# A change to a kernel

A Trainium2 kernel in raw Bass. Each change is traced through the code before it is run; then its result is given, and at the end why.

## The inputs

The reference program's inputs, by name, type and shape:

~~~text
x: float32 [16, 256, 256]
ctx_1024: float32 [16, 256, 256]
L0_xattn_igate_kernel: float32 [768, 8]
L0_xattn_igate_bias: float32 [8]
L0_xattn_fgate_kernel: float32 [768, 8]
L0_xattn_fgate_bias: float32 [8]
L0_xattn_outnorm_weight: float32 [8, 32]
L0_ffn_w12: float32 [8, 1024, 256]
L0_ffn_w3: float32 [8, 256, 512]
L0_ffn_gate_w: float32 [8, 256]
~~~

## The kernel

This version passes the check below. Parts that the changes do not touch are left out, as marked.

~~~python
from contextlib import ExitStack
import numpy as np
import concourse.bass as bass
from concourse import mybir
ALU = mybir.AluOpType
ACT = mybir.ActivationFunctionType
AX = mybir.AxisListType
F32 = mybir.dt.float32
F32R = mybir.dt.float32r
BF16 = mybir.dt.bfloat16
I32 = mybir.dt.int32
U32 = mybir.dt.uint32
P = 128
B, S, E = 16, 256, 256
NH, DH = 8, 32
NE, HID = 8, 512
TOPK = 2
NC = S // P
NK = E // P
HG = P // DH
NG = NH // HG
DV = DH + 1
N = B * S
NT = N // P
TILES = (N * TOPK + NE * (P - 1)) // P
ROWS = N + P
ROW = E + NE
KH = HID // P
NX = 4
KS = float(DH) ** -0.5
LN_EPS, HEAD_EPS, NORM_EPS = 1e-5, 1e-6, 1e-6
PARTS = 3
MASKED = -1e30
def wait(eng, sem, value):
    if isinstance(value, int) and value <= 0:
        return
    eng.wait_ge(sem, value)
class Steps:
    def __init__(self, eng, sem, base):
        self.eng, self.sem, self.base, self.n = eng, sem, base, 0
    def then(self, ins):
        ins.then_inc(self.sem, 1)
        self.n += 1
        self.eng.wait_ge(self.sem, self.base + self.n)
def build(nc, x, ctx, ctxv, ctxT, gkq, gkk, gkv, ibias, fbias, onw, w12T, w3T, gateT, ident, identb,
          maskT, trib, marks, iota, out):
    qT_dram = nc.dram_tensor("qT_scratch", (B, P, NG, S), F32).ap()
    gate_dram = nc.dram_tensor("gate_scratch", (B, 2 * NH, S), F32).ap()
    negM_dram = nc.dram_tensor("negM_scratch", (PARTS, B * NH, S), BF16).ap()
    g_dram = nc.dram_tensor("g_scratch", (B, PARTS, NH, S), BF16).ap()
    table = nc.dram_tensor("token_table", (ROWS, ROW), F32).ap()
# ... lines 52 to 57 left out
    with ExitStack() as stack:
        def sb(name, shape, dt=F32, on=None):
            return (on or stack).enter_context(nc.sbuf_tensor(name, shape, dt))
        def sem(name):
            return stack.enter_context(nc.semaphore(name))
        bank = [stack.enter_context(nc.psum_tensor(f"bank{i}", [P, 512], F32)) for i in range(8)]
        w12h = sb("w12h", [P, NE, NK, 2 * HID], F32R)
        w12l = sb("w12l", [P, NE, NK, 2 * HID], F32R)
        id_f = sb("id_f", [P, P])
        id_b = sb("id_b", [P, P], BF16)
# ... lines 68 to 71 left out
        etab = sb("etab", [P, TILES], I32)
        index = sb("index", [P, TILES], U32)
        early = ExitStack()
        cols = sb("cols", [P, 4, B * NH], on=early)
        eps = sb("eps", [P, 2], on=early)
        onwb = sb("onwb", [P, NH, DH], on=early)
        mask4 = sb("mask4", [P, HG * P], BF16, on=early)
        wst = [sb(f"wst{i}", [P, HID], on=early) for i in range(2)]
        a = ExitStack()
        gq, gk, gv, gc = (sb(n, [P, NK, 2 * NH], on=a) for n in ("gq", "gk", "gv", "gc"))
        ib, fb = (sb(n, [P, 1], on=a) for n in ("ib", "fb"))
        X1 = [sb(f"x1_{i}", [P, NC, E], on=a) for i in range(4)]
        CT1 = [sb(f"ct1_{i}", [P, NK, S], on=a) for i in range(4)]
        Q1 = [sb(f"q1_{i}", [P, NC, E], on=a) for i in range(2)]
        QT1 = [sb(f"qt1_{i}", [P, NK, S], on=a) for i in range(2)]
        GS1 = [sb(f"gs1_{i}", [2 * NH, S], on=a) for i in range(2)]
        st1 = [sb(f"st1_{i}", [P, NC, 6], on=a) for i in range(4)]
        mv1 = [sb(f"mv1_{i}", [P, NC, 2], on=a) for i in range(4)]
        lnv1 = [sb(f"lnv1_{i}", [P, NC], on=a) for i in range(4)]
        rs1 = [sb(f"rs1_{i}", [P, NC], on=a) for i in range(4)]
        gi, gf, fa, fm, fe, fl, lsg, cs, g, M, negM, mx, zeros = (
            sb(n, [P, S], on=a) for n in ("gi", "gf", "fa", "fm", "fe", "fl", "lsg", "cs", "g_", "M_",
                                          "negM", "mx", "zeros"))
        dcol = sb("dcol", [P, 4, P], on=a)
        parts = sb("parts", [P, 2, PARTS, S], BF16, on=a)
        rest = sb("rest", [P, 2, PARTS - 1, S], on=a)
        zrow = sb("zrow", [P, ROW], on=a)
        a.close()
        m = ExitStack()
        X = [sb(f"x3_{i}", [P, NC, NH, DH], on=m) for i in range(2)]
        KT = [sb(f"kt{i}", [P, NG, S], on=m) for i in range(2)]
        QBD = [sb(f"qbd{i}", [P, NG, HG, S], on=m) for i in range(2)]
        QTB = [sb(f"qtb{i}", [P, NG, P], on=m) for i in range(2)]
        LG = [sb(f"lg{i}", [PARTS * (NH + 1), S], BF16, on=m) for i in range(2)]
        RM = [sb(f"rm{i}", [PARTS * (NH + 1), NH, S], BF16, on=m) for i in range(2)]
        KN = [sb(f"kn{i}", [P, E], on=m) for i in range(2)]
        AUG = [sb(f"aug{i}", [P, NC, NH, DV], on=m) for i in range(2)]
        VW = [sb(f"vw{i}", [P, NH, DV], on=m) for i in range(2)]
        D = [sb(f"d{i}", [P, HG * P], on=m) for i in range(2)]
        C = [sb(f"c{i}", [P, HG * P], on=m) for i in range(2)]
        KVB = [sb(f"kvb{i}", [P, NG, HG, DV], on=m) for i in range(2)]
        TOT = [sb(f"tot{i}", [P, NC * NH, DV], on=m) for i in range(2)]
        X2N = [sb(f"x2n{i}", [P, NC, E], on=m) for i in range(2)]
        X2T = sb("x2t", [P, NC * NK, P], on=m)
        wabs, wmax, wden, rec, mu, var, z, z2, lnz, zp, sc = (
            sb(n, [P, NC * NH], on=m)
            for n in ("wabs", "wmax", "wden", "rec", "mu", "var", "z_", "z2_", "lnz", "zp", "sc"))
        st3 = sb("st3", [P, NC, 6], on=m)
        mv3 = sb("mv3", [P, NC, 2], on=m)
        lnv3 = sb("lnv3", [P, NC], on=m)
        rs3 = sb("rs3", [P, NC], on=m)
        m.close()
        early.close()
        f = ExitStack()
        w3 = sb("w3", [P, NE, KH, E], on=f)
        r = ExitStack()
        SCN = NT * NE
        def rt(name, w, dt=F32):
            return sb(name, [P, w], dt, on=r)
        m1, m2, first, ex, den2, p1, p2, zer = (
            rt(n, NT) for n in ("m1", "m2", "first", "ex", "den2", "p1", "p2", "zer"))
        ta, tb, oh1, oh2, s2, pw, cum, slotS = (
            rt(n, SCN) for n in ("ta", "tb", "oh1", "oh2", "s2", "pw", "cum", "slotS"))
        abf = rt("abf", SCN, BF16)
# ... lines 136 to 139 left out
        OHP = [rt(f"ohp{i}", P, BF16) for i in range(2)]
        OHJ = [rt(f"ohj{i}", 2 * TILES, BF16) for i in range(2)]
# ... lines 142 to 144 left out
        XG = [sb(f"xg{i}", [P, ROW], on=f) for i in range(NX)]
        XH = [sb(f"xh{i}", [P, NK, P], F32R, on=f) for i in range(2)]
        XL = [sb(f"xl{i}", [P, NK, P], F32R, on=f) for i in range(2)]
        SG = [sb(f"sg{i}", [P, HID], on=f) for i in range(2)]
        HD = [sb(f"hd{i}", [P, HID], on=f) for i in range(2)]
        HT = [sb(f"ht{i}", [P, KH, P], on=f) for i in range(2)]
        YS = [sb(f"ys{i}", [P, E], on=f) for i in range(2)]
        PC = [sb(f"pc{i}", [P, 1], on=f) for i in range(NX)]
        IXG = [sb(f"ixg{i}", [P, 1], U32, on=f) for i in range(NX)]
        IXS = [sb(f"ixs{i}", [P, 1], U32, on=f) for i in range(2)]
        f.close()
        def sems(*names):
            return tuple(sem(n) for n in names)
        def two(name):
            return [sem(f"{name}_{i}") for i in range(2)]
# ... lines 160 to 169 left out
        abs_ready, log_ready, g_ready, dcol_ready, cols_psum, cols_ready = sems(
            "abs_ready", "log_ready", "g_ready", "dcol_ready", "cols_psum", "cols_ready")
        wst_in = two("wst_in")
        w_hi, w_lo = sems("w_hi", "w_lo")
        in3, inx, x_out, row_out = two("in3"), two("inx"), two("x_out"), two("row_out")
        zeroed, marks_in, y_done = sems("zeroed", "marks_in", "y_done")
        e_ready, d_ready, s_ready, c_ready = sems("e_ready", "d_ready", "s_ready", "c_ready")
        vw_ready, kv_psum, kvb_ready, pv_group, inter_ready = sems(
            "vw_ready", "kv_psum", "kvb_ready", "pv_group", "inter_ready")
# ... lines 179 to 194 left out
        def gating(eng, step):
            for b in range(4):
                step(b, b)
            with eng.Fori(1, B // 4) as it:
                for x in range(4):
                    step(it * 4 + x, x)
            for b in range(B, B + 2):
                step(b, b % 4)
        def mixing(eng, step):
            for b in range(4):
                step(b, b % 2)
            with eng.Fori(2, B // 2) as it:
                step(it * 2, 0)
                step(it * 2 + 1, 1)
            for b in range(B, B + 3):
                step(b, b % 2)
        def has(b, back):
            return not isinstance(b, int) or 0 <= b - back < B
        def expert_tiles(eng, step):
            for j in range(NX):
                step(j, j)
            with eng.Fori(1, TILES // NX) as it:
                for x in range(NX):
                    step(it * NX + x, x)
            for x in range(NX):
                step(TILES // NX * NX + x, x)
        def stages(j):
            if not isinstance(j, int):
                return True, True, True
            return j < TILES, j + 1 < TILES, j >= 1
        N_CONST = 12
        K1 = 2 * NC
        LOADS3 = 3 + HG + 3
        block = stack.enter_context(nc.Block())
        @block.sync
        def _(sp):
            for dst, src in ((gq, gkq), (gk, gkk), (gv, gkv), (gate_w, gateT)):
                sp.dma_start(dst[:], src.rearrange("p (k g) -> p k g", k=NK)).then_inc(consts_in, 16)
            for dst, src in ((ib, ibias), (fb, fbias), (id_f, ident), (id_b, identb), (mask4, maskT), (io, iota)):
                sp.dma_start(dst[:], src).then_inc(consts_in, 16)
            sp.dma_start(tri[:], trib.rearrange("p (a q) -> p a q", a=2)).then_inc(consts_in, 16)
            sp.dma_start(onwb[:], onw.rearrange("p (h d) -> p h d", h=NH)).then_inc(consts_in, 16)
            def load_w(piece, i):
                wait(sp, w_lo, piece - 1)
                sp.dma_start(wst[i][:], w12T[:, bass.ds(piece * HID, HID)]).then_inc(wst_in[i], 16)
            def load1(b, x):
                if has(b, 0):
                    wait(sp, q_ready, b - 3)
                    sp.dma_start(X1[x][:], x_t[b]).then_inc(x1_in[x], 16)
                    wait(sp, gates_psum, b - 3)
                    sp.dma_start(CT1[x][:], ctxT_t[b]).then_inc(ct1_in[x], 16)
                    load_w(b, x % 2)
            gating(sp, load1)
            sp.wait_ge(zero_rows, 1)
            sp.dma_start(table[N:ROWS, :], zrow[:]).then_inc(zero_out, 16)
            sp.dma_start(out[N:ROWS, :], zrow[:, 0:E]).then_inc(zero_out, 16)
            for i in range(2):
                sp.wait_ge(gate_out[i], 16 * (B // 2))
            for k, dst in enumerate((gi, gf)):
                sp.dma_start(dst[:], gate_dram[:, k * NH:(k + 1) * NH, :]).then_inc(pair_in, 16)
            sp.wait_ge(parts_ready, 2 * PARTS)
            sp.dma_start(negM_dram.rearrange("a q s -> q a s"), parts[:, 0]).then_inc(parts_out, 16)
            for q in range(PARTS):
                sp.dma_start(g_dram[:, q], parts[:, 1, q, :]).then_inc(parts_out, 16)
            sp.wait_ge(parts_out, 16 * (1 + PARTS))
            for i in range(2):
                sp.wait_ge(qT_out[i], 16 * (B // 2))
            sp.wait_ge(zero_out, 32)
            sp.wait_ge(cols_ready, 1)
            sp.wait_ge(zeroed, 1)
            for i in range(2):
                sp.dma_start(LG[i][0:PARTS, :], marks[0:PARTS, 0:S]).then_inc(marks_in, 16)
                sp.dma_start(RM[i][PARTS:PARTS * (NH + 1), :, :],
                             marks[PARTS:PARTS * (NH + 1), :].rearrange("q (h s) -> q h s", h=NH)
                             ).then_inc(marks_in, 16)
            def store(b, i):
                sp.wait_ge(x2n_ready, b + 1)
                sp.dma_start(out_t[b], X[i][:].rearrange("p c h d -> p c (h d)")).then_inc(x_out[i], 16)
                sp.dma_start(table_t[b], X2N[i][:]).then_inc(row_out[i], 16)
            def step(b, i):
                o = 1 - i
                if has(b, 0):
                    wait(sp, inter_ready, b - 1)
                    sp.dma_start(KT[i][:], ctxT_t[b]).then_inc(in3[i], 16)
                    sp.dma_start(AUG[i][:].rearrange("p c h d -> p c (h d)"), ctxv_t[b]).then_inc(in3[i], 16)
                    sp.dma_start(KN[i][:], ctx_t[b, :, 0, :]).then_inc(in3[i], 16)
                    for j in range(HG):
                        sp.dma_start(QBD[i][j * DH:(j + 1) * DH, :, j, :],
                                     qT_dram[b, j * DH:(j + 1) * DH]).then_inc(in3[i], 16)
                    sp.dma_start(QTB[i][:], qT_dram[b, :, :, P:S]).then_inc(in3[i], 16)
                    sp.dma_start(LG[i][PARTS:, :], g_dram[b].rearrange("q h s -> (q h) s")).then_inc(in3[i], 16)
                    sp.dma_start(RM[i][0:PARTS, :, :],
                                 negM_dram[:, bass.ds(b * NH, NH), :]).then_inc(in3[i], 16)
                if has(b, 3):
                    store(b - 3, o)
                if has(b, 1):
                    wait(sp, x_out[o], 8 * (b - 1 - o))
                    sp.dma_start(X[o][:].rearrange("p c h d -> p c (h d)"), x_t[b - 1]).then_inc(inx[o], 16)
                if has(b, 0):
                    load_w(b + B, i)
            mixing(sp, step)
            for i in range(2):
                sp.wait_ge(x_out[i], 16 * (B // 2))
                sp.wait_ge(row_out[i], 16 * (B // 2))
            sp.wait_ge(score_ready, B)
            for e in range(NE):
                sp.dma_start(w3[:, e], w3T[:, e * KH * E:(e + 1) * KH * E].rearrange(
                    "p (k d) -> p k d", k=KH)).then_inc(w3_in, 16)
            sp.wait_ge(probs_ready, 1)
            sp.dma_start(table[0:N, E:ROW].rearrange("(t p) e -> p t e", p=P),
                         pw[:].rearrange("p (t e) -> p t e", e=NE)).then_inc(probs_out, 16)
            sp.wait_ge(w3_in, 16 * NE)
            sp.wait_ge(probs_out, 16)
        @block.scalar
        def _(act):
            def power(out_, log_, in_, column, counter, n, ready):
                nc.scalar.activation(log_, in_, ACT.Ln, bias=eps[:, column:column + 1]).then_inc(counter, 1)
                act.wait_ge(counter, n)
                nc.scalar.activation(out_, log_, ACT.Exp, scale=-0.5).then_inc(ready, 1)
            def high(piece, i, count):
                act.wait_ge(wst_in[i], count)
                nc.scalar.copy(w12h[:].rearrange("p e k h -> p (e k h)")[:, bass.ds(piece * HID, HID)],
                               wst[i][:]).then_inc(w_hi, 1)
            def stage1(b, x):
                i, o = x % 2, 1 - x % 2
                if has(b, 0):
                    act.wait_ge(ln1_steps, K1 * (b + 1))
                    power(rs1[x][:], lnv1[x][:], mv1[x][:, :, 1], 0, ln1_log, b + 1, ln1_rstd)
                if has(b, 1):
                    a_ = b - 1
                    act.wait_ge(qT_psum, a_ + 1)
                    wait(act, gates_psum, a_ - 1)
                    wait(act, qT_out[o], 8 * (a_ - o))
                    nc.scalar.copy(QT1[o][:].rearrange("p k s -> p (k s)"), bank[o][:]).then_inc(qT_ready, 1)
                    act.wait_ge(qT_ready, a_ + 1)
                    act.dma_start(qT_dram[a_], QT1[o][:]).then_inc(qT_out[o], 16)
                if has(b, 2):
                    a_ = b - 2
                    act.wait_ge(gates_psum, a_ + 1)
                    wait(act, gate_out[i], 8 * (a_ - i))
                    nc.scalar.copy(GS1[i][:], bank[2 + i][0:2 * NH, 0:S]).then_inc(gates_ready, 1)
                    act.wait_ge(gates_ready, a_ + 1)
                    act.dma_start(gate_dram[a_], GS1[i][:]).then_inc(gate_out[i], 16)
                if has(b, 0):
                    high(b, i, 8 * (b - i) + 16)
            nc.scalar.preload_act_table_set("natural_log_exp_and_others")
            act.wait_ge(eps_set, 1)
            gating(act, stage1)
            act.wait_ge(pair_in, 32)
            nc.scalar.activation(fa[:], gf[:], ACT.Abs, bias=fb[:, 0:1]).then_inc(abs_ready, 1)
            act.wait_ge(abs_ready, 1)
            nc.scalar.activation(fe[:], fa[:], ACT.Exp, scale=-1.0).then_inc(pair_act, 1)
            act.wait_ge(pair_act, 1)
            nc.scalar.activation(fl[:], fe[:], ACT.Ln, bias=1.0).then_inc(log_ready, 1)
            act.wait_ge(g_ready, 1)
            nc.scalar.activation(dcol[:, 0, :], g[:, 0:P], ACT.Exp, bias=negM[:, P - 1:P])
            nc.scalar.activation(dcol[:, 1, :], negM[:, P:S], ACT.Exp, bias=M[:, P - 1:P])
            nc.scalar.activation(dcol[:, 2:4, :].rearrange("p a s -> p (a s)"), mx[:], ACT.Exp,
                                 scale=-1.0).then_inc(dcol_ready, 1)
            def step(b, i):
                o = 1 - i
                if has(b, 1):
                    act.wait_ge(pv_group, 2 * NG * (b - 1) + NG)
                    wait(act, x2_ready, b - 2)
                    nc.scalar.copy(TOT[o][:, 0:NH, :].rearrange("p h d -> p (h d)"),
                                   bank[4][:, 0:NH * DV]).then_inc(o0_taken, 1)
                def weights(n):
                    if has(b, 0):
                        k = b * 2 * NG + n
                        act.wait_ge(e_ready, k + 1)
                        wait(act, c_ready, k - 1)
                        nc.scalar.activation(D[n % 2][:], bank[n % 2][:], ACT.Exp).then_inc(d_ready, 1)
                weights(0)
                weights(1)
                if has(b, 0):
                    act.wait_ge(kv_psum, b + 1)
                    wait(act, inter_ready, b - 1)
                    for j in range(HG):
                        lo, hi = j * DH, (j + 1) * DH
                        kv = bank[6][lo:hi, 0:NG * HG * DV].rearrange("p (n j d) -> p n j d", n=NG, j=HG)
                        nc.scalar.mul(KVB[i][lo:hi, :, j, :], kv[:, :, j, :], KS).then_inc(kvb_ready, 1)
                weights(2)
                if has(b, 1):
                    act.wait_ge(cen_ready, b)
                    wait(act, row_out[o], 8 * (b - 1 - o))
                    wait(act, x2t_psum, b - 2)
                    nc.scalar.activation(X2N[o][:].rearrange("p c (h d) -> p (c h) d", h=NH),
                                         TOT[o][:, :, 0:DH], ACT.Square).then_inc(sq_ready, 1)
                if has(b, 3):
                    act.wait_ge(x2t_psum, b - 2)
                    wait(act, score_psum, b - 3)
                    nc.scalar.copy(X2T[:].rearrange("p k s -> p (k s)"), bank[7][:]).then_inc(x2t_ready, 1)
                weights(3)
                if has(b, 2):
                    act.wait_ge(late_steps, 2 * NC * (b - 1))
                    power(rs3[:], lnv3[:], mv3[:, :, 1], 0, var3_log, b - 1, rstd3)
                if has(b, 1):
                    act.wait_ge(z_ready, b)
                    power(zp[:], lnz[:], z2[:], 1, z_log, b, zpow_ready)
                if has(b, 0):
                    high(b + B, i, 8 * (b - i) + 16 + 16 * (B // 2))
            mixing(act, step)
# ... lines 397 to 415 left out
            def weigh(j, x):
                act.wait_ge(xg_in[x], (16 // NX) * (j - x) + 16)
                wait(act, ys_ready, j - NX + 1)
                e = act.value_load(etab[0:1, bass.ds(j, 1)], min_val=0, max_val=NE - 1)
                nc.scalar.copy(PC[x][:], XG[x][:, bass.ds(e + E, 1)]).then_inc(pc_ready, 1)
            act.wait_ge(tables, 1)
            act.wait_ge(xt_psum, 1)
# ... lines 423 to 426 left out
        def _(dve):
# ... lines 428 to 434 left out
            def stage1(b, x):
                if has(b, 0):
                    st = Steps(dve, ln1_steps, K1 * b)
                    dve.wait_ge(x1_in[x], 4 * (b - x) + 16)
# ... lines 439 to 443 left out
                    assert st.n == K1
                if has(b, 1):
                    a_, y, o = b - 1, (x - 1) % 4, 1 - x % 2
                    dve.wait_ge(ln1_rstd, a_ + 1)
                    wait(dve, qT_psum, a_ - 1)
                    for c in range(NC):
                        ins = v.tensor_scalar(Q1[o][:, c, :], X1[y][:, c, :], mv1[y][:, c, 0:1],
                                              rs1[y][:, c:c + 1], ALU.subtract, ALU.mult)
                    ins.then_inc(q_ready, 1)
            gating(dve, stage1)
            st = Steps(dve, pair_dve, 1)
            dve.wait_ge(pair_in, 32)
            dve.wait_ge(pair_dve, 1)
            st.then(v.tensor_scalar(fm[:], gf[:], fb[:, 0:1], 0.0, ALU.add, ALU.min))
            dve.wait_ge(log_ready, 1)
            st.then(v.tensor_tensor(lsg[:], fm[:], fl[:], ALU.subtract))
            st.then(v.tensor_tensor_scan(cs[:], lsg[:], zeros[:], 0.0, ALU.add, ALU.add))
            st.then(v.scalar_tensor_tensor(g[:], gi[:], ib[:, 0:1], cs[:], ALU.add, ALU.subtract))
            st.then(v.tensor_tensor_scan(M[:], g[:], g[:], -3.0e38, ALU.max, ALU.max))
            st.then(v.tensor_scalar(negM[:], M[:], -1.0, None, ALU.mult))
            v.tensor_tensor(mx[:], cs[:], M[:], ALU.add).then_inc(g_ready, 1)
            for k, src in enumerate((negM, g)):
                for q in range(PARTS):
                    v.tensor_copy(parts[:, k, q, :], src[:]).then_inc(parts_ready, 1)
                    dve.wait_ge(parts_ready, k * PARTS + q + 1)
                    if q + 1 < PARTS:
                        st.then(v.tensor_tensor(rest[:, k, q, :], src[:], parts[:, k, q, :], ALU.subtract))
                        src = rest[:, k, q, :]
            dve.wait_ge(cols_psum, 1)
            v.tensor_copy(cols[:].rearrange("p a q -> p (a q)"), bank[0][:]).then_inc(cols_ready, 1)
            dve.wait_ge(cols_ready, 1)
            dve.wait_ge(parts_out, 16 * (1 + PARTS))
            for i in range(2):
                dve.wait_ge(qT_out[i], 16 * (B // 2))
            dve.wait_ge(zero_out, 32)
            for i in range(2):
                v.memset(QBD[i][:], 0.0)
                ins = v.memset(KVB[i][:], 0.0)
            ins.then_inc(zeroed, 1)
            K3 = 7
            def heads(t):
                return t[:].unsqueeze(2).broadcast_to([P, NC * NH, DH])
            def step(b, i):
                pb, lb, o = b - 1, b - 2, 1 - i
                main, post, late = has(b, 0), has(b, 1), has(b, 2)
                st = Steps(dve, post_steps, K3 * pb)
                tot_ = TOT[o]
                vals = tot_[:, :, 0:DH]
                def combine(n):
                    if main:
                        k = b * 2 * NG + n
                        dve.wait_ge(s_ready, k + 1)
                        dve.wait_ge(d_ready, k + 1)
                        wait(dve, pv_group, k - 1)
                        v.scalar_tensor_tensor(C[n % 2][:], bank[2 + n % 2][:], KS, D[n % 2][:],
                                               ALU.mult, ALU.mult).then_inc(c_ready, 1)
                combine(0)
                if post:
                    dve.wait_ge(inter_ready, pb + 1)
                    wait(dve, x2_ready, pb - 1)
                    fac = cols[:, 1, bass.ds(pb * NH, NH)].unsqueeze(2).broadcast_to([P, NH, DV])
                    st.then(v.tensor_tensor(tot_[:, NH:, :], bank[7][:, 0:NH * DV].rearrange("p (h d) -> p h d", h=NH),
                                            fac, ALU.mult))
                    v.tensor_tensor(tot_[:, NH:, :], tot_[:, NH:, :],
                                    bank[5][:, 0:NH * DV].rearrange("p (h d) -> p h d", h=NH),
                                    ALU.add).then_inc(o1_taken, 1)
                combine(1)
                if post:
                    dve.wait_ge(o1_taken, pb + 1)
                    dve.wait_ge(o0_taken, pb + 1)
                    sums = tot_[:, :, DH]
                    st.then(v.scalar_tensor_tensor(wabs[:], sums, -1.0, sums, ALU.mult, ALU.max))
                    st.then(v.tensor_tensor(wmax[:].rearrange("p (c h) -> p c h", c=NC),
                                            wabs[:].rearrange("p (c h) -> p c h", c=NC),
                                            cols[:, 2:4, bass.ds(pb * NH, NH)], ALU.max))
                    st.then(v.tensor_scalar(wden[:], wmax[:], NORM_EPS, None, ALU.add))
                    v.reciprocal(rec[:], wden[:])
                    st.then(v.tensor_reduce(mu[:], vals, AX.X, ALU.add))
                    v.scalar_tensor_tensor(vals, heads(mu), -1.0 / DH, vals, ALU.mult, ALU.add
                                           ).then_inc(cen_ready, 1)
                combine(2)
# ... lines 525 to 534 left out
                if post:
                    dve.wait_ge(sq_ready, pb + 1)
                    st.then(v.tensor_reduce(var[:], X2N[o][:].rearrange("p c (h d) -> p (c h) d", h=NH), AX.X, ALU.add))
                    st.then(v.scalar_tensor_tensor(z[:], var[:], 1.0 / DH, rec[:], ALU.mult, ALU.mult))
                    v.tensor_tensor(z2[:], z[:], rec[:], ALU.mult).then_inc(z_ready, 1)
                combine(3)
# ... lines 541 to 547 left out
                if post:
# ... lines 549 to 551 left out
                    assert st.n == K3, st.n
                if has(b, 3):
                    dve.wait_ge(score_psum, b - 2)
                    v.tensor_copy(scores[:, bass.ds((b - 3) * NC, NC), :],
                                  bank[6][:, NH * DV:NH * DV + NC * NE].rearrange("p (c e) -> p c e", c=NC)
                                  ).then_inc(score_ready, 1)
            mixing(dve, step)
            st = Steps(dve, r_steps, 0)
            def te(t):
                return t[:].rearrange("p (t e) -> p t e", e=NE)
            def over_e(t):
                return t[:].unsqueeze(2).broadcast_to([P, NT, NE])
# ... lines 564 to 568 left out
            def argmax(src, best, onehot):
                st.then(v.tensor_reduce(best[:], src, AX.X, ALU.max))
                st.then(v.tensor_tensor(te(ta), src, over_e(best), ALU.is_equal))
                st.then(v.scalar_tensor_tensor(te(tb), te(ta), float(-NE), io_e, ALU.mult, ALU.add))
                st.then(v.tensor_reduce(first[:], te(tb), AX.X, ALU.min))
                st.then(v.tensor_tensor(te(onehot), te(tb), over_e(first), ALU.is_equal))
# ... lines 575 to 616 left out
            def onehot(t, k):
                n = t * TOPK + k
                wait(dve, inverted, n - 1)
                v.tensor_scalar(OHP[k][:], io[:, 0:P], pf[:, bass.ds(n, 1)], None, ALU.is_equal)
                v.tensor_scalar(OHJ[k][:, 0:TILES], io[:, 0:TILES], jf[:, bass.ds(n, 1)], io[:, P:P + 1],
                                ALU.is_equal, ALU.mult)
                v.tensor_scalar(OHJ[k][:, TILES:], io[:, 0:TILES], jf[:, bass.ds(n, 1)], io[:, bass.ds(t + 1, 1)],
                                ALU.is_equal, ALU.mult).then_inc(onehots, 1)
            for k in range(TOPK):
# ... lines 626 to 635 left out
            def low(j, i):
                dve.wait_ge(xh_ready, j + 1)
                wait(dve, up_ready, 2 * (j - 1))
                v.tensor_tensor(XL[i][:].rearrange("p k s -> p (k s)"), bank[4][:, 0:E],
                                XH[i][:].bitcast(F32).rearrange("p k s -> p (k s)"),
                                ALU.subtract).then_inc(xl_ready, 1)
# ... lines 642 to 660 left out
        def _(pool):
            q = nc.gpsimd
            def low(piece, i):
                pool.wait_ge(w_hi, piece + 1)
                at = bass.ds(piece * HID, HID)
                q.tensor_tensor(w12l[:].rearrange("p e k h -> p (e k h)")[:, at], wst[i][:],
                                w12h[:].bitcast(F32).rearrange("p e k h -> p (e k h)")[:, at],
                                ALU.subtract).then_inc(w_lo, 1)
            def stage1(b, x):
                if has(b, 0):
                    low(b, x % 2)
            gating(pool, stage1)
            pool.wait_ge(cols_ready, 1)
            def step(b, i):
                pb, o = b - 2, 1 - i
                if has(b, 0):
                    pool.wait_ge(in3[i], 16 * LOADS3 * ((b - i) // 2 + 1) if isinstance(b, int)
                                 else (b - i) * (8 * LOADS3) + 16 * LOADS3)
                    wait(pool, inter_ready, b - 1)
                    q.tensor_tensor(VW[i][:], AUG[i][:, 0],
                                    cols[:, 0, bass.ds(b * NH, NH)].unsqueeze(2).broadcast_to([P, NH, DV]),
                                    ALU.mult).then_inc(vw_ready, 1)
                if has(b, 2):
                    parts_ = [TOT[i][:, c * NH:(c + 1) * NH, 0:DH] for c in range(NC)]
                    pool.wait_ge(sc_ready, pb + 1)
                    for c in range(NC):
                        ins = q.tensor_tensor(parts_[c], parts_[c], sc[:, c * NH:(c + 1) * NH].unsqueeze(2)
                                              .broadcast_to([P, NH, DH]), ALU.mult).then_inc(mix_steps, 1)
                    for c in range(NC):
                        pool.wait_ge(mix_steps, 2 * NC * pb + c + 1)
                        if c == NC - 1:
                            pool.sem_inc(y_done, 1)
                        q.tensor_tensor(parts_[c], parts_[c], onwb[:], ALU.mult).then_inc(mix_steps, 1)
                    pool.wait_ge(inx[i], 8 * (pb - i) + 16)
                    for c in range(NC):
                        pool.wait_ge(mix_steps, 2 * NC * pb + NC + c + 1)
                        ins = q.tensor_tensor(X[i][:, c], X[i][:, c], parts_[c], ALU.add)
                    ins.then_inc(x2_ready, 1)
                if has(b, 1):
                    low(b - 1 + B, o)
            mixing(pool, step)
            def gather(j, x):
                wait(pool, xt_psum, j - NX + 1)
                wait(pool, pc_ready, j - NX + 1)
                pool.sem_inc(pool_carrier, 1)
                q.tensor_copy(IXG[x][:], index[:, bass.ds(j, 1)]).then_inc(ixg_ready, 1)
                pool.wait_ge(ixg_ready, j + 1)
                pool.sem_inc(pool_carrier, 1)
                q.indirect_dma_start(out=XG[x][:], out_offset=None, in_=table,
                                     in_offset=bass.IndirectOffsetOnAxis(ap=IXG[x][:, 0:1], axis=0)
                                     ).then_inc(xg_in[x], 16)
            def add(j, i):
                wait(pool, y_added, 16 * j)
                pool.sem_inc(pool_carrier, 1)
                q.tensor_copy(IXS[i][:], index[:, bass.ds(j, 1)]).then_inc(ixs_ready, 1)
                pool.wait_ge(ixs_ready, j + 1)
                pool.wait_ge(ys_ready, j + 1)
                pool.sem_inc(pool_carrier, 1)
                q.indirect_dma_start(out=out, out_offset=bass.IndirectOffsetOnAxis(ap=IXS[i][:, 0:1], axis=0),
                                     in_=YS[i][:], in_offset=None, compute_op=ALU.add).then_inc(y_added, 16)
            def expert(j, x):
                if not isinstance(j, int) or j + NX - 1 < TILES:
                    gather(j + NX - 1, (x - 1) % NX)
                if stages(j)[2]:
                    add(j - 1, 1 - x % 2)
# ... lines 726 to 736 left out
        def _(pe):
            mm = nc.tensor.matmul
            pe.wait_ge(consts_in, 16 * N_CONST)
            pe.wait_ge(gc_ready, 1)
            def turn(b, i):
                pe.wait_ge(q_ready, b + 1)
                wait(pe, qT_ready, b - 1)
                for k in range(NK):
                    for c in range(NC):
                        ins = nc.tensor.transpose(bank[i][:, k * S + c * P:k * S + (c + 1) * P],
                                                  Q1[i][:, c, k * P:(k + 1) * P], id_f[:])
                ins.then_inc(qT_psum, 1)
            def gates(b, x):
                pe.wait_ge(qT_ready, b + 1)
                pe.wait_ge(ct1_in[x], 4 * (b - x) + 16)
                wait(pe, gates_ready, b - 1)
                i = x % 2
                o = bank[2 + i][0:2 * NH, 0:S]
                for k in range(NK):
                    mm(o, gq[:, k, :], QT1[i][:, k, :], start=(k == 0), stop=False)
                for k in range(NK):
                    ins = mm(o, gc[:, k, :], CT1[x][:, k, :], start=False, stop=(k == NK - 1))
                ins.then_inc(gates_psum, 1)
            def stage1(b, x):
                if has(b, 1):
                    turn(b - 1, 1 - x % 2)
                if has(b, 2):
                    gates(b - 2, (x - 2) % 4)
            gating(pe, stage1)
            pe.wait_ge(dcol_ready, 1)
            for k in range(4):
                ins = nc.tensor.transpose(bank[0][:, k * P:(k + 1) * P], dcol[:, k, :], id_f[:])
            ins.then_inc(cols_psum, 1)
            pe.wait_ge(cols_ready, 1)
            pe.wait_ge(marks_in, 64)
            def step(b, i):
                main, late, o = has(b, 0), has(b, 3), 1 - i
                def exponents(n):
                    c, hg = n // NG, n % NG
                    k = b * 2 * NG + n
                    wait(pe, d_ready, k - 1)
                    mm(bank[n % 2][:], LG[i][:, c * P:(c + 1) * P],
                       RM[i][:, hg * HG:(hg + 1) * HG, c * P:(c + 1) * P], start=True, stop=False)
                    mm(bank[n % 2][:], id_b[:], mask4[:], start=False, stop=True).then_inc(e_ready, 1)
                    wait(pe, c_ready, k - 1)
                    mm(bank[2 + n % 2][:], KT[i][:, hg, c * P:(c + 1) * P],
                       QBD[i][:, hg, :, c * P:(c + 1) * P], start=True, stop=True).then_inc(s_ready, 1)
                def values(n):
                    c, hg = n // NG, n % NG
                    pe.wait_ge(c_ready, b * 2 * NG + n + 1)
                    if n == 0:
                        wait(pe, o0_taken, b)
                    if n == NG:
                        wait(pe, o1_taken, b)
                    for j in range(HG):
                        h = hg * HG + j
                        ins = mm(bank[4 + c][:, h * DV:(h + 1) * DV], C[n % 2][:, j * P:(j + 1) * P],
                                 AUG[i][:, c, h, :], start=True, stop=True)
                    ins.then_inc(pv_group, 1)
                if main:
                    pe.wait_ge(in3[i], 16 * LOADS3 * ((b - i) // 2 + 1) if isinstance(b, int)
                               else (b - i) * (8 * LOADS3) + 16 * LOADS3)
                    exponents(0)
                    exponents(1)
                    pe.wait_ge(vw_ready, b + 1)
                    wait(pe, score_ready, b - 3)
                    wait(pe, kvb_ready, HG * b)
                    for n in range(NG):
                        ins = mm(bank[6][:, n * HG * DV:(n + 1) * HG * DV], KN[i][:, n * P:(n + 1) * P],
                                 VW[i][:, n * HG:(n + 1) * HG, :], start=True, stop=True)
                    ins.then_inc(kv_psum, 1)
                    values(0)
                    exponents(2)
                if late:
                    pe.wait_ge(x2n_ready, b - 2)
                    pe.wait_ge(o1_taken, min(b, B) if isinstance(b, int) else b)
                    for n in range(NC * NK):
                        ins = nc.tensor.transpose(bank[7][:, n * P:(n + 1) * P],
                                                  X2N[o][:, n // NK, n % NK * P:(n % NK + 1) * P], id_f[:])
                    ins.then_inc(x2t_psum, 1)
                if main:
                    values(1)
                    exponents(3)
                    values(2)
                if late:
                    pe.wait_ge(x2t_ready, b - 2)
                    wait(pe, score_ready, b - 3)
                    if main:
                        pe.wait_ge(kvb_ready, HG * (b + 1))
                    for c in range(NC):
                        at = NH * DV + c * NE
                        for k in range(NK):
                            ins = mm(bank[6][:, at:at + NE], X2T[:, c * NK + k, :], gate_w[:, k, :],
                                     start=(k == 0), stop=(k == NK - 1))
                    ins.then_inc(score_psum, 1)
                if main:
                    values(3)
                    pe.wait_ge(kvb_ready, HG * (b + 1))
                    wait(pe, o1_taken, b)
                    wait(pe, x2t_ready, b - 2)
                    for n in range(NG):
                        ins = mm(bank[7][:, n * HG * DV:(n + 1) * HG * DV], QTB[i][:, n, :],
                                 KVB[i][:, n].rearrange("p j d -> p (j d)"), start=True, stop=True)
                    ins.then_inc(inter_ready, 1)
            mixing(pe, step)
            pe.wait_ge(r_ones, 1)
            mm(bank[0][:, 0:SCN], tri[:, 0, :], abf[:], start=True, stop=True)
            mm(bank[0][:, SCN:2 * SCN], tri[:, 1, :], abf[:], start=True, stop=True).then_inc(r_counts, 1)
            def invert(n, k, start=False, stop=False):
                pe.wait_ge(onehots, n + 1)
                mm(bank[1][:, 0:2 * TILES], OHP[k][:], OHJ[k][:], start=start, stop=stop).then_inc(inverted, 1)
            for k in range(TOPK):
                invert(k, k, start=(k == 0))
            with pe.Fori(1, NT - 1) as t:
                for k in range(TOPK):
                    invert(t * TOPK + k, k)
            for k in range(TOPK):
                invert((NT - 1) * TOPK + k, k, stop=(k == TOPK - 1))
            def rows(j, x):
                pe.wait_ge(xg_in[x], (16 // NX) * (j - x) + 16)
                wait(pe, xl_ready, j)
                for k in range(NK):
                    ins = nc.tensor.transpose(bank[4][:, k * P:(k + 1) * P], XG[x][:, k * P:(k + 1) * P], id_f[:])
                ins.then_inc(xt_psum, 1)
            def expert(j, x):
                i, o = x % 2, 1 - x % 2
                up, ahead, down = stages(j)
                def half_up(half):
                    acc = bank[2 * i + half][:]
                    for k in range(NK):
                        wh = w12h[:, bass.ds(e, 1), k, half * HID:(half + 1) * HID].rearrange("p a h -> p (a h)")
                        wl = w12l[:, bass.ds(e, 1), k, half * HID:(half + 1) * HID].rearrange("p a h -> p (a h)")
                        mm(acc, XH[i][:, k, :], wl, start=(k == 0), stop=False)
                        mm(acc, XL[i][:, k, :], wh, start=False, stop=False)
                        ins = mm(acc, XH[i][:, k, :], wh, start=False, stop=(k == NK - 1))
                    ins.then_inc(up_ready, 1)
                if up:
                    e = pe.value_load(etab[0:1, bass.ds(j, 1)], min_val=0, max_val=NE - 1)
                    pe.wait_ge(xl_ready, j + 1)
                    wait(pe, hd_ready, j - 1)
# ... lines 877 to 887 left out
                if down:
                    ed = pe.value_load(etab[0:1, bass.ds(j - 1, 1)], min_val=0, max_val=NE - 1)
                    pe.wait_ge(ht_ready, j)
                    wait(pe, ys_ready, j - 1)
                    for k in range(KH):
                        ins = mm(bank[6][:, 0:E], HT[o][:, k, :],
                                 w3[:, bass.ds(ed, 1), k, :].rearrange("p a d -> p (a d)"),
                                 start=(k == 0), stop=(k == KH - 1))
                    ins.then_inc(y_psum, 1)
# ... lines 897 to 900 left out
_OUT = (ROWS, E)
def kernel(x, ctx_1024, L0_xattn_igate_kernel, L0_xattn_igate_bias, L0_xattn_fgate_kernel,
# ... lines 903 to 915 left out
    marks[PARTS:] = np.tile(np.repeat(np.eye(NH), S, axis=1), (PARTS, 1))
    ins = {
        "x": a["x"].reshape(N, E),
        "ctx": ctx2,
        "ctxv": np.concatenate([ctx2.reshape(N, NH, DH), np.ones((N, NH, 1), np.float32)], axis=2).reshape(N, NH * DV),
        "ctxT": ctx2.T,
        "gkq": gk[0], "gkk": gk[1], "gkv": gk[2],
        "ibias": np.tile(a["ib"], B)[:, None],
        "fbias": np.tile(a["fb"], B)[:, None],
        "onw": np.broadcast_to(a["onw"].reshape(1, E), (P, E)),
        "w12T": a["w12"].transpose(2, 0, 1).reshape(NK, P, NE, 2 * HID).transpose(1, 2, 0, 3).reshape(P, -1),
        "w3T": a["w3"].transpose(2, 0, 1).reshape(KH, P, NE, E).transpose(1, 2, 0, 3).reshape(P, -1),
        "gateT": a["gate"].T.reshape(NK, P, NE).transpose(1, 0, 2).reshape(P, -1),
        "ident": np.eye(P, dtype=np.float32),
        "identb": np.eye(P).astype(bf),
        "maskT": np.tile(np.where(p > q, MASKED, 0.0), (1, HG)).astype(bf),
# ... lines 932 to 937 left out
    for name, v in ins.items():
        arrays["in_" + name] = np.ascontiguousarray(v)
        args.append(nc.dram_tensor("in_" + name, v.shape, mybir.dt.from_np(v.dtype), kind="ExternalInput").ap())
    args.append(nc.dram_tensor("out_rows", _OUT, F32, kind="ExternalOutput").ap())
# ... lines 942 to 945 left out
~~~

## The check

Each version is built for the chip and then run in the instruction-level simulator with its race detector on. The run must end, and the outputs must be finite and agree with the reference within bounds. A version can fail by a data race, a semaphore race, a deadlock, NaN or inf, wrong values, a read of memory that it has not written, or a refusal by the build. The simulator fills memory that was never written with NaN and refuses most reads of bytes that still belong to an earlier tile. The race detector takes semaphore waits and drains, with what follows from them, as order. Queue order serves between TensorE's matmuls and transposes, except in the row-tile case below; on another engine it does not order a compute instruction's write after an earlier compute instruction's read, whatever the distance. It also counts as data races, when nothing orders them, two engines on one PSUM bank and 32-partition quadrant, reads included; two matmuls from different row tiles of one tiling mode into one bank and quadrant; and two Pool instructions in which different Q7 cores both read or both write the same 16 partitions, the cores being counted from each operand's start partition. A wait on an engine's compute instruction covers its earlier compute instructions. Most reads of SBUF or PSUM bytes last written under another tensor's name are refused, padding included.

## Change 1, to the kernel above

~~~diff
--- before.py
+++ after.py
@@ -100,8 +100,7 @@
         m = ExitStack()
         X = [sb(f"x3_{i}", [P, NC, NH, DH], on=m) for i in range(2)]
         KT = [sb(f"kt{i}", [P, NG, S], on=m) for i in range(2)]
-        QBD = [sb(f"qbd{i}", [P, NG, HG, S], on=m) for i in range(2)]
-        QTB = [sb(f"qtb{i}", [P, NG, P], on=m) for i in range(2)]
+        QT = [sb(f"qt{i}", [P, NG, S], on=m) for i in range(2)]
         LG = [sb(f"lg{i}", [PARTS * (NH + 1), S], BF16, on=m) for i in range(2)]
         RM = [sb(f"rm{i}", [PARTS * (NH + 1), NH, S], BF16, on=m) for i in range(2)]
         KN = [sb(f"kn{i}", [P, E], on=m) for i in range(2)]
@@ -224,7 +223,7 @@
             return j < TILES, j + 1 < TILES, j >= 1
         N_CONST = 12
         K1 = 2 * NC
-        LOADS3 = 3 + HG + 3
+        LOADS3 = 6
         block = stack.enter_context(nc.Block())
         @block.sync
         def _(sp):
@@ -278,10 +277,7 @@
                     sp.dma_start(KT[i][:], ctxT_t[b]).then_inc(in3[i], 16)
                     sp.dma_start(AUG[i][:].rearrange("p c h d -> p c (h d)"), ctxv_t[b]).then_inc(in3[i], 16)
                     sp.dma_start(KN[i][:], ctx_t[b, :, 0, :]).then_inc(in3[i], 16)
-                    for j in range(HG):
-                        sp.dma_start(QBD[i][j * DH:(j + 1) * DH, :, j, :],
-                                     qT_dram[b, j * DH:(j + 1) * DH]).then_inc(in3[i], 16)
-                    sp.dma_start(QTB[i][:], qT_dram[b, :, :, P:S]).then_inc(in3[i], 16)
+                    sp.dma_start(QT[i][:], qT_dram[b]).then_inc(in3[i], 16)
                     sp.dma_start(LG[i][PARTS:, :], g_dram[b].rearrange("q h s -> (q h) s")).then_inc(in3[i], 16)
                     sp.dma_start(RM[i][0:PARTS, :, :],
                                  negM_dram[:, bass.ds(b * NH, NH), :]).then_inc(in3[i], 16)
@@ -290,8 +286,6 @@
                 if has(b, 1):
                     wait(sp, x_out[o], 8 * (b - 1 - o))
                     sp.dma_start(X[o][:].rearrange("p c h d -> p c (h d)"), x_t[b - 1]).then_inc(inx[o], 16)
-                if has(b, 0):
-                    load_w(b + B, i)
             mixing(sp, step)
             for i in range(2):
                 sp.wait_ge(x_out[i], 16 * (B // 2))
@@ -353,6 +347,9 @@
                                  scale=-1.0).then_inc(dcol_ready, 1)
             def step(b, i):
                 o = 1 - i
+                if has(b, 0):
+                    act.wait_ge(w_lo, b + B - 1)
+                    act.dma_start(wst[i][:], w12T[:, bass.ds((b + B) * HID, HID)]).then_inc(wst_in[i], 16)
                 if has(b, 1):
                     act.wait_ge(pv_group, 2 * NG * (b - 1) + NG)
                     wait(act, x2_ready, b - 2)
@@ -477,7 +474,6 @@
                 dve.wait_ge(qT_out[i], 16 * (B // 2))
             dve.wait_ge(zero_out, 32)
             for i in range(2):
-                v.memset(QBD[i][:], 0.0)
                 ins = v.memset(KVB[i][:], 0.0)
             ins.then_inc(zeroed, 1)
             K3 = 7
@@ -779,8 +775,11 @@
                        RM[i][:, hg * HG:(hg + 1) * HG, c * P:(c + 1) * P], start=True, stop=False)
                     mm(bank[n % 2][:], id_b[:], mask4[:], start=False, stop=True).then_inc(e_ready, 1)
                     wait(pe, c_ready, k - 1)
-                    mm(bank[2 + n % 2][:], KT[i][:, hg, c * P:(c + 1) * P],
-                       QBD[i][:, hg, :, c * P:(c + 1) * P], start=True, stop=True).then_inc(s_ready, 1)
+                    for j in range(HG):
+                        rows_ = slice(j * DH, (j + 1) * DH)
+                        ins = mm(bank[2 + n % 2][:, j * P:(j + 1) * P], KT[i][rows_, hg, c * P:(c + 1) * P],
+                                 QT[i][rows_, hg, c * P:(c + 1) * P], start=True, stop=True)
+                    ins.then_inc(s_ready, 1)
                 def values(n):
                     c, hg = n // NG, n % NG
                     pe.wait_ge(c_ready, b * 2 * NG + n + 1)
@@ -835,7 +834,7 @@
                     wait(pe, o1_taken, b)
                     wait(pe, x2t_ready, b - 2)
                     for n in range(NG):
-                        ins = mm(bank[7][:, n * HG * DV:(n + 1) * HG * DV], QTB[i][:, n, :],
+                        ins = mm(bank[7][:, n * HG * DV:(n + 1) * HG * DV], QT[i][:, n, P:S],
                                  KVB[i][:, n].rearrange("p j d -> p (j d)"), start=True, stop=True)
                     ins.then_inc(inter_ready, 1)
             mixing(pe, step)
~~~

### Trace

1. Hunks in order.
- Allocation: `QBD` [128,2,4,256] and `QTB` [128,2,128] are replaced by `QT` [128,2,256], two slots; later tensors of stack `m` move down.
- `LOADS3` goes from 10 to 6; it sets the `in3[i]` thresholds on PE and Pool.
- SP `step`: four `QBD` loads and the `QTB` load become one load `QT[i][:] <- qT_dram[b]` on `in3[i]`.
- SP `step`: `load_w(b + B, i)` is removed, and with it `wait(sp, w_lo, piece - 1)`.
- ACT `step`: a new wait on `w_lo` and a DMA into `wst[i]` on `wst_in[i]`.
- DVE: the `QBD` memset is removed; `zeroed` stays on the last `KVB` memset.
- PE `exponents`: one matmul into `bank[2 + n % 2]` becomes four, on partition slices of `KT` and `QT`; `s_ready` sits on the last.
- PE inter matmul into `bank[7]`: the stationary operand is `QT[i][:, n, P:S]`.

2. Space. Per slot and partition, `QBD` took 2·4·256·4 = 8192 bytes and `QTB` 1024; `QT` takes 2·256·4 = 2048. Stack `m` shrinks by 2·7168 = 14336 bytes, so no sum is needed.

3. Does `QT` land on bytes still in use by stack `a`? Stacks `a` and `m` start at the same address. Before its first load SP waits on `parts_out`, `qT_out[i]` ≥ 128, `zero_out` ≥ 32, `cols_ready` and `zeroed`. `cols_ready` follows `cols_psum`, which follows `dcol_ready`, so ACT's reads of `g`, `negM`, `M`, `mx` and PE's reads of `dcol` are complete. `parts_out` follows `parts_ready` ≥ 6, which covers DVE's work on stack `a`. The first write of `QT` is the DMA itself, over the whole tile, under the name `qt{i}`. The `KVB` memsets at their new address follow the same DVE waits. These waits close the question.

4. Count of `in3[i]`. The loads per step are now `KT`, `AUG`, `KN`, `QT`, `LG`, `RM`: six, 96 per step. For b = 0, i = 0 the wait is 16·6·1 = 96; for b = 3, i = 1 it is 192; in the loop for b = 4, i = 0 it is 4·48 + 96 = 288, the third load of slot 0; for b = 15, i = 1 it is 14·48 + 96 = 768 = 8·96. Each threshold is a full count. The next load on the slot is held by `wait(sp, inter_ready, b - 1)`, which PE raises after its `in3` wait for b − 2; Pool's wait for b − 2 precedes `vw_ready`, which PE also awaits. The thresholds match.

5. Reuse and source of `QT[i]`. The last reader for batch b is the inter matmul, which carries `inter_ready` (value b + 1). The load for b + 2 waits for `inter_ready` ≥ b + 1. The source `qT_dram[b]` has shape [128,2,256], equal to the tile, and `qT_out[i]` ≥ 128 orders all sixteen stores first. `QT[i][:, n, P:S]` holds the elements that `qT_dram[b, :, :, P:S]` gave `QTB`; it is a 128×128 fp32 SBUF operand. The values into `bank[7]` are unchanged.

6. The moved weight load. ACT may issue a plain DMA; no cast is involved, `wst` being fp32. For b = 0 it waits for `w_lo` ≥ 15; Pool's gating phase brings `w_lo` to 16. The previous piece in `wst[0]` is 14: `low(14)` gives `w_lo` = 15, and it waited for `w_hi` ≥ 15, ACT's copy of piece 14. Both readers are complete. For b = 1 the wait is 16, met by `low(15)`. For b = 2 it is 17, from `low(16)` at the end of Pool step 1, which needs `w_hi` ≥ 17 from the end of ACT step 0. Pool step 1 also needs `in3[1]` and `inter_ready` ≥ 0, neither depending on ACT step 2.

7. Can this wait form a cycle in a middle trip? At b = 8 ACT waits for `w_lo` ≥ 23, from `low(22)` at the end of Pool step 7. That step needs `inter_ready` ≥ 6 (PE step 5), `sc_ready` ≥ 6 for pb = 5, `inx[1]` for batch 5 (SP step 6) and `w_hi` ≥ 23 (ACT step 6). The lines that raise `sc_ready` are left out. The printed inputs for batch 5, `zpow_ready` and `sq_ready`, come from ACT step 6. On the printed lines nothing in Pool step 7 needs ACT step 8. At b = 15 the wait is 30, and `high(31, 1, 8·14 + 16 + 128 = 256)` matches sixteen loads on `wst_in[1]`. The DMA stands first in the step and `high` waits for it last. No deadlock shows here.

8. The removed SP wait on `w_lo`. It ordered SP behind Pool step b − 1. The stores wait on `x2n_ready`, the `X[o]` load on `x_out[o]`, the `in3` loads on `inter_ready`. Pool's read of `AUG[i]` for b − 2 precedes `vw_ready`, then `kv_psum`, then `inter_ready` = b − 1. Each SP access keeps its own wait.

9. The four score matmuls, values. For b = 0, n = 0 (c = 0, hg = 0): j = 0 contracts partitions 0–31 into `bank[2]` columns 0–127; j = 1 partitions 32–63 into columns 128–255; j = 2 partitions 64–95 into 256–383; j = 3 partitions 96–127 into 384–511. Each equals the old block-diagonal product for head j. All have `start=True, stop=True`; a later start clears bits and not data, and nothing accumulates. The arithmetic is right, and all 512 columns that `combine` reads are written.

10. The four score matmuls, placement. Both operands have K = 32 and start at partition 32j. The Trainium skill, "TensorE: Matmul & The Clock Gate", states that the row of the tile position follows the operands' start partition, at 0, 32, 64 or 96, and that K = 32 matmuls in distinct row groups run concurrently, starting about 4 ns apart. So the positions are legal, and the four are row tiles 0 to 3 of one tiling mode (32 rows, 128 columns). Each output spans partitions 0–127 of the same bank, so all four quadrants are shared.

11. Does anything order them? Between the four `mm` calls there is no wait and no drain; `ins.then_inc(s_ready, 1)` comes after the loop and only DVE waits on it. The Trainium skill, "PSUM — Partial Sum Buffer", states that different row tiles may not access one bank at the same time, that software must synchronise them, and that disjoint columns of one bank and quadrant still collide. The check excludes row tiles from queue order and names this case a data race. The pair j = 0 and j = 1 in `bank[2]` is therefore an unordered bank conflict.

12. When is it met? PE reaches `exponents(0)` for b = 0 after `cols_ready`, `marks_in` ≥ 64 and `in3[0]` ≥ 96, all met by steps 3 and 4. `wait(pe, d_ready, -1)` and `wait(pe, c_ready, -1)` return at once. The conflict occurs in the first mixing trip and repeats for every n, in `bank[3]` for odd n.

13. Weighing. Counts, reuse of `QT` and `wst`, values and the printed wait chains hold. One fault stands: four matmuls from different row tiles write one PSUM bank with only queue order between them, on every schedule, before any output is formed. The printed lines give no ground for a build refusal. The forecast is a data race on `bank[2]` at b = 0, n = 0.

Verdict before the run: it fails with a data race (chance of passing: 4 in 100).

### Result

The version failed with a data race.

~~~text
PsumBankConflict: PSUM bank conflict (core 0): PE WRITE(bank2) and the earlier PE WRITE(bank2) both use PSUM bank 2, partitions 0-31, and nothing orders them: the earlier instruction is PE instruction #135 and engine PE is only synchronized with PE instructions through #132. PSUM collision: two Tensor Engine matmuls from different row tiles (stationary operands at SBUF partitions 0 and 32, tiling mode 32x128) write the same PSUM bank quadrant (partitions 0-127 and 0-127) without ordering. The PE array runs different row tiles of one tiling mode concurrently; on trn2 this is NRT error 1004 (PSUM_COLLISION) at 4 or more fp32 columns per matmul and silently wrong sums at 1-2 columns.
Prior Instruction I-2920 :  PE Matmult out=[dt.float32@bank2_set:[[512, 128], [1, 128]]] in=[dt.float32@qt0_set:[[512, 32], [1, 128]], dt.float32@kt0_set:[[512, 32], [1, 128]]] start_tensor_calc=True stop_tensor_calc=True tile_size=(32, 128) tile_position=(0, 0) 
Current Instruction I-2921 :  PE Matmult out=[dt.float32@bank2_set+128:[[512, 128], [1, 128]]] in=[dt.float32@qt0_set+16384:[[512, 32], [1, 128]], dt.float32@kt0_set+16384:[[512, 32], [1, 128]]] start_tensor_calc=True stop_tensor_calc=True tile_size=(32, 128) tile_position=(32, 0) 
~~~

## Trying a fix

Steps 10 and 11 found this: the pair, I-2920 at `tile_position` (0, 0) and I-2921 at (32, 0), is j = 0 and j = 1 in `bank2`. Each score matmul needs a completion wait before the next; a separate semaphore leaves the `s_ready` counts alone.

~~~diff
--- before.py
+++ after.py
@@ -174,4 +174,5 @@
         zeroed, marks_in, y_done = sems("zeroed", "marks_in", "y_done")
         e_ready, d_ready, s_ready, c_ready = sems("e_ready", "d_ready", "s_ready", "c_ready")
+        score_tiles = sem("score_tiles")
         vw_ready, kv_psum, kvb_ready, pv_group, inter_ready = sems(
             "vw_ready", "kv_psum", "kvb_ready", "pv_group", "inter_ready")
@@ -780,4 +781,7 @@
                         ins = mm(bank[2 + n % 2][:, j * P:(j + 1) * P], KT[i][rows_, hg, c * P:(c + 1) * P],
                                  QT[i][rows_, hg, c * P:(c + 1) * P], start=True, stop=True)
+                        if j < HG - 1:
+                            ins.then_inc(score_tiles, 1)
+                            pe.wait_ge(score_tiles, k * (HG - 1) + j + 1)
                     ins.then_inc(s_ready, 1)
                 def values(n):
~~~

Three increments per `k` give the targets 3k + 1 to 3k + 3, so each row tile starts after the last has completed. The fourth is ordered before the bank's next use through `s_ready` and `c_ready`. PE waits only on its own earlier matmuls, so no cycle arises. One more semaphore is needed. The remaining risk is a fault hidden behind the first, in the shifted addresses or the moved weight load; the printed waits seem to cover both. Chance of passing: 85 in 100.

The patched version passed the check.

The run bears out the cause and shows no second fault; the patched version was not run on a chip. The patch cures the fault: each later row tile starts after the earlier one has completed. It gives up the overlap of the four score matmuls and adds one semaphore, while the dense `QT` load, the dropped `QBD` memset and the weight load on ACT stay. No other printed loop splits its operands into row tiles.

## Why change 1 failed

The deciding rule is in the Trainium skill, "PSUM — Partial Sum Buffer": row tiles of one tiling mode run concurrently, and software must keep them apart in one bank and quadrant. With 128 fp32 columns per matmul, a chip would raise the collision error too. Before the change one matmul over all 128 partitions of `KT[i]` and the block-diagonal `QBD[i]` wrote the bank, so no second row tile was there.

The trace in hindsight. The forecast before the first run was right. Steps 10 and 11 decided it, and step 12 placed it. Step 7 rested on left-out lines, those that raise `sc_ready`; the patched version keeps the weight load on ACT and passes, which settles that doubt, and steps 6 and 8, for the simulator. The patched version also keeps `QT` and the four matmuls, so the counts of step 4, the reuse of `QT` in step 5 and the values of step 9 were now run and compared with the reference, and they held.

To carry over. When one 128-row matmul is split into matmuls on partition slices of its operands, check where each writes: different row tiles of one tiling mode that write one PSUM bank and quadrant, with no wait on completion or explicit drain between them, collide even on disjoint columns, and TensorE queue order does not separate them.
